# Gated cross-attention block with a quantized feed-forward part

A Trainium2 kernel in raw Bass, and a series of changes to it. Each change is traced through the code, then its result is given.

The kernel projects queries, keys and values into DRAM, attends, projects the result out and runs the feed-forward part, each phase as one block in which the engines are ordered by counting semaphores. In `attend` one unit is 512 query rows of a head: `scores` fills PSUM banks 0 to 3, the vector engine reduces them to row maxima, and `turn_maxima` transposes the negated maxima into bank 4 or 5, from which `copy_maxima` takes them. `keys` computes 16 transposed score tiles per unit, also in banks 4 and 5; `key_bank` alternates the banks over 17 jobs per unit, job `ROW_AT` = 14 being the turned maxima of the next unit. `exps` turns each tile into `probT`, `values` accumulates in bank 6, and `fold` gathers values and sums in bank 7. `by_path` selects steps that limit the scores or steps that do not.

## The inputs

The reference program's inputs, by name, type and shape:

~~~text
x: float32 [4, 1024, 512]
ctx_768: float32 [4, 2048, 384]
g_xattn: float32 [1]
g_ffn: float32 [1]
L0_xattn_Wq: float32 [512, 512]
L0_xattn_bq: float32 [512]
L0_xattn_Wk: float32 [384, 512]
L0_xattn_bk: float32 [512]
L0_xattn_Wv: float32 [384, 512]
L0_xattn_bv: float32 [512]
L0_xattn_Wo: float32 [512, 512]
L0_xattn_bo: float32 [512]
L0_ffn_ln_gamma: float32 [512]
L0_ffn_ln_beta: float32 [512]
L0_ffn_fc1_q: int32 [512, 2048]
L0_ffn_fc1_scales: float32 [4, 2048]
L0_ffn_fc1_bias: float32 [2048]
L0_ffn_fc2_q: int32 [2048, 512]
L0_ffn_fc2_scales: float32 [16, 512]
L0_ffn_fc2_bias: float32 [512]
~~~

## The kernel

This version passes the check below. Parts that the changes do not touch are left out, as marked.

~~~python
from contextlib import ExitStack
import concourse.bass as bass
from concourse import mybir
ALU = mybir.AluOpType
ACT = mybir.ActivationFunctionType
AX_X = mybir.AxisListType.X
F32 = mybir.dt.float32
F32R = mybir.dt.float32r
I32 = mybir.dt.int32
P = 128
BANK = 512
HEADS = 16
D = 32
CLAMP = 10000.0
EPS = 1e-5
ZERO_POINT = 128.0
def need(eng, sem, value):
    if isinstance(value, int) and value <= 0:
        return
    eng.wait_ge(sem, value)
def wait_alone(eng, sem, value, passed):
    eng.wait_ge(sem, value)
    eng.sem_inc(passed, 1)
def at(base, slot, lag, unroll, total):
    item = unroll * base + (slot - lag)
    if isinstance(item, int) and not 0 <= item < total:
        return None
    return item
def run_steps(eng, step, total, unroll, first=1, last=0, tail=0):
    bodies = total // unroll
    for base in range(first):
        for slot in range(unroll):
            step(base, slot)
    with eng.Fori(first, bodies - last) as base:
        for slot in range(unroll):
            step(base, slot)
    for s in range((bodies - last) * unroll, total + tail):
        step(s // unroll, s % unroll)
class Core:
    def __init__(self, nc, ctx):
        self.nc, self.ctx = nc, ctx
        self.ps = ctx.enter_context(nc.psum_tensor("ps", [P, 8, BANK], F32))
    def sb(self, ctx, name, shape, dt=F32):
        return ctx.enter_context(self.nc.sbuf_tensor(name, shape, dt))
    def sem(self, ctx, name):
        return ctx.enter_context(self.nc.semaphore(name))
def add_squares(pool, part, square, total, tiles, c, part_done, bound_done):
    for m in range(tiles):
        pool.wait_ge(part_done, tiles * c + m + 1)
# ... lines 50 to 54 left out
def project_queries(k, A, x, wq, bq, qT_d):
    nc, ps = k.nc, k.ps
    B, SQ, C = x.shape
    KT = C // P
    CH = B * SQ // BANK
    PER = SQ // BANK
    TT = BANK // P
    SCALE = float(D) ** -0.5
    x_rows = x.rearrange("b (t p) c -> (b t) p c", p=P)
    with ExitStack() as ctx:
# ... lines 65 to 117 left out
            def step(base, slot):
                if (c := at(base, slot, 2, 2, CH)) is not None:
                    add_squares(pool, q_hi[slot], square, A["q_sq_sum"], KT, c, qhi_done, bound_done)
            run_steps(pool, step, CH, 2, first=2, tail=2)
        @block.sync
        def _(sp):
            def step(base, slot):
                if (s := at(base, slot, 0, 2, CH)) is not None:
                    need(sp, x_turned, KT * (s - 1))
                    sp.dma_start(x_in[slot][:, :, :], x_rows[bass.ds(TT * s, TT)].rearrange("t p c -> p t c")) \
                        .then_inc(x_loaded[slot], 16)
                if (c := at(base, slot, 3, 2, CH)) is not None:
                    batch, chunk = base + (slot - 3) // PER, (slot - 3) % PER
                    need(sp, qhi_done, KT * (c + 1))
                    need(sp, qlo_done, KT * (c + 1))
                    for part, q in ((0, q_hi), (1, q_lo)):
                        dst = qT_d[part][bass.ds(C * batch, C), BANK * chunk:BANK * (chunk + 1)]
                        sp.dma_start(dst.rearrange("(m p) n -> p m n", p=P), q[chunk][:, :, :].bitcast(F32)) \
                            .then_inc(q_stored[chunk], 16)
            assert PER == 2
            sp.dma_start(w[:, :, :], wq.rearrange("(k p) n -> p k n", p=P)).then_inc(w_in, 16)
            sp.dma_start(bias_raw[:, :], bq.rearrange("(m p) -> p m", p=P),
                         allow_slow_non_contiguous=True).then_inc(w_in, 16)
            run_steps(sp, step, CH, 2, first=2, tail=3)
            for i in range(2):
                sp.wait_ge(q_stored[i], 32 * (CH // 2))
        @block.tensor
        def _(pe):
            def step(base, slot):
                par = (slot - 1) % 2
                if (c := at(base, slot, 1, 2, CH)) is not None:
                    need(pe, norm_done, TT * (c + 1))
                    for kt in range(KT):
                        need(pe, xlo_done, KT * (c - 1) + kt + 1)
                        for t in range(TT):
                            mm = pe.transpose(ps[:, kt, P * t:P * (t + 1)], x_in[par][:, t, P * kt:P * (kt + 1)],
                                              A["ident"][:, :])
                        mm.then_inc(x_turned, 1)
                if (c := at(base, slot, 2, 2, CH)) is not None:
                    need(pe, xhi_done, KT * (c + 1))
                    need(pe, xlo_done, KT * (c + 1))
                    for m in range(KT):
                        need(pe, qlo_done, KT * (c - 1) + m + 1)
                        parts = [(a, b, kt) for kt in range(KT)
                                 for a, b in ((w_hi, xT_hi), (w_lo, xT_hi), (w_hi, xT_lo))]
                        for n, (a, b, kt) in enumerate(parts):
                            mm = pe.matmul(ps[:, 4 + m, :], a[:, kt, P * m:P * (m + 1)], b[slot][:, kt, :],
                                           start=(n == 0), stop=(n == len(parts) - 1))
                        mm.then_inc(q_done, 1)
            pe.wait_ge(const, 11)
            pe.wait_ge(setup, 4)
            run_steps(pe, step, CH, 2, first=2, tail=2)
        @block.scalar
        def _(act):
            def step(base, slot):
                par = (slot - 1) % 2
                if (c := at(base, slot, 1, 2, CH)) is not None:
                    need(act, q_done, KT * (c - 1))
                    for kt in range(KT):
                        need(act, x_turned, KT * c + kt + 1)
                        act.activation(xT_hi[par][:, kt, :], ps[:, kt, :], ACT.Identity).then_inc(xhi_done, 1)
                if (s := at(base, slot, 0, 2, CH)) is not None:
                    need(act, mv_done, TT * (s + 1))
                    act.activation(std[:, :], meanvar[:, :, 1], ACT.Sqrt, bias=eps[:, 0:1]).then_inc(std_done, 1)
                if (c := at(base, slot, 2, 2, CH)) is not None:
                    need(act, q_stored[slot], 32 * base - 32)
                    need(act, bound_done, 2 * KT * (c - 1))
                    for m in range(KT):
                        need(act, q_done, KT * c + m + 1)
                        act.activation(q_hi[slot][:, m, :], ps[:, 4 + m, :], ACT.Identity, bias=bias[:, m:m + 1]) \
                            .then_inc(qhi_done, 1)
# ... lines 189 to 235 left out
def project_keys_values(k, A, ctx_in, wk, bk, wv, bv, kT_d, v_d):
    nc, ps = k.nc, k.ps
    B, SK, CK = ctx_in.shape
    C = wk.shape[1]
    KT, MT = CK // P, C // P
    CH = B * SK // BANK
    PER = SK // BANK
    TT = BANK // P
    OUT = MT + TT
    rows = ctx_in.rearrange("b (t p) c -> (b t) p c", p=P)
    with ExitStack() as ctx:
# ... lines 247 to 282 left out
        def _(pool):
            def step(base, slot):
                if (c := at(base, slot, 1, 2, CH)) is not None:
                    add_squares(pool, k_hi[(slot - 1) % 2], square, A["k_sq_sum"], MT, c, khi_done,
                                        bound_done)
            run_steps(pool, step, CH, 2, first=2, tail=1)
        @block.sync
        def _(sp):
            def step(base, slot):
                par = slot % 2
                if (s := at(base, slot, 0, PER, CH)) is not None:
                    need(sp, c_turned, KT * (s - 1))
                    sp.dma_start(c_in[par][:, :, :], rows[bass.ds(TT * s, TT)].rearrange("t p c -> p t c")) \
                        .then_inc(c_loaded[par], 16)
                if (c := at(base, slot, 2, PER, CH)) is not None:
                    batch, chunk = base + (slot - 2) // PER, (slot - 2) % PER
                    par = chunk % 2
                    need(sp, khi_done, MT * (c + 1))
                    need(sp, klo_done, MT * (c + 1))
                    for part, kk in ((0, k_hi), (1, k_lo)):
                        dst = kT_d[part][bass.ds(C * batch, C), BANK * chunk:BANK * (chunk + 1)]
                        sp.dma_start(dst.rearrange("(m p) n -> p m n", p=P), kk[par][:, :, :].bitcast(F32)) \
                            .then_inc(stored[par], 16)
                    need(sp, v_done, TT * (c + 1))
                    dst = v_d[bass.ds(HEADS * batch, HEADS), :, TT * D * chunk:TT * D * (chunk + 1)]
                    sp.dma_start(dst.rearrange("h p n -> p h n"), v_out[par][:, :, :]).then_inc(stored[par], 16)
            for i, src in enumerate((wk, wv)):
                sp.dma_start(w[i][:, :, :], src.rearrange("(k p) n -> p k n", p=P)).then_inc(w_in, 16)
            sp.dma_start(k_bias[:, :], bk.rearrange("(m p) -> p m", p=P),
                         allow_slow_non_contiguous=True).then_inc(w_in, 16)
            sp.dma_start(v_bias[:, :], bv.partition_broadcast(P)).then_inc(w_in, 16)
            run_steps(sp, step, CH, PER, first=1, tail=2)
            for i in range(2):
                sp.wait_ge(stored[i], 48 * (CH // 2))
        @block.tensor
        def _(pe):
            def step(base, slot):
                if (s := at(base, slot, 0, 2, CH)) is not None:
                    pe.wait_ge(c_loaded[slot], 16 * base + 16)
                    for kt in range(KT):
                        need(pe, clo_done, KT * (s - 1) + kt + 1)
                        for t in range(TT):
                            mm = pe.transpose(ps[:, kt, P * t:P * (t + 1)], c_in[slot][:, t, P * kt:P * (kt + 1)],
                                              A["ident"][:, :])
                        mm.then_inc(c_turned, 1)
                if (c := at(base, slot, 1, 2, CH)) is not None:
                    par = (slot - 1) % 2
                    need(pe, chi_done, KT * (c + 1))
                    need(pe, clo_done, KT * (c + 1))
                    for m in range(MT):
                        need(pe, v_done, TT * (c - 1) + m + 1)
                        parts = [(a, b, kt) for kt in range(KT)
                                 for a, b in ((w_hi, cT_hi), (w_lo, cT_hi), (w_hi, cT_lo))]
                        for n, (a, b, kt) in enumerate(parts):
                            mm = pe.matmul(ps[:, 4 + m, :], a[0][:, kt, P * m:P * (m + 1)], b[par][:, kt, :],
                                           start=(n == 0), stop=(n == len(parts) - 1))
                        mm.then_inc(kv_done, 1)
                    for t in range(TT):
                        need(pe, klo_done, MT * c + t + 1)
                        parts = [(a, b, kt) for kt in range(KT)
                                 for a, b in ((cT_hi, w_hi), (cT_hi, w_lo), (cT_lo, w_hi))]
                        for n, (a, b, kt) in enumerate(parts):
                            mm = pe.matmul(ps[:, 4 + t, :], a[par][:, kt, P * t:P * (t + 1)], b[1][:, kt, :],
                                           start=(n == 0), stop=(n == len(parts) - 1))
                        mm.then_inc(kv_done, 1)
            pe.wait_ge(setup, 4)
            run_steps(pe, step, CH, 2, first=2, tail=1)
            pe.wait_ge(path, 5)
            for i in range(3):
                mm = pe.transpose(ps[0:1, 0, P * i:P * (i + 1)], ends[:, i:i + 1], A["ident"][:, :])
            mm.then_inc(path_pe, 1)
            pe.wait_ge(path, 10)
            pe.matmul(ps[:, 1, 0:1], one_row[:, :], pick[:, 2:3], start=True, stop=True).then_inc(path_pe, 1)
        @block.scalar
        def _(act):
            def step(base, slot):
                if (s := at(base, slot, 0, 2, CH)) is not None:
                    need(act, kv_done, OUT * (s - 1))
                    for kt in range(KT):
                        need(act, c_turned, KT * s + kt + 1)
                        act.activation(cT_hi[slot][:, kt, :], ps[:, kt, :], ACT.Identity).then_inc(chi_done, 1)
                if (c := at(base, slot, 1, 2, CH)) is not None:
                    par = (slot - 1) % 2
                    need(act, stored[par], 48 * (base + (slot - 1) // 2))
                    need(act, bound_done, 2 * MT * (c - 1))
                    for m in range(MT):
                        need(act, kv_done, OUT * c + m + 1)
                        act.activation(k_hi[par][:, m, :], ps[:, 4 + m, :], ACT.Identity, bias=k_bias[:, m:m + 1]) \
                            .then_inc(khi_done, 1)
# ... lines 372 to 374 left out
        def _(dve):
            def step(base, slot):
                if (s := at(base, slot, 0, 2, CH)) is not None:
                    need(dve, kv_done, OUT * (s - 1))
                    for kt in range(KT):
                        need(dve, chi_done, KT * s + kt + 1)
                        dve.tensor_tensor(cT_lo[slot][:, kt, :], ps[:, kt, :], cT_hi[slot][:, kt, :].bitcast(F32),
                                          ALU.subtract).then_inc(clo_done, 1)
                if (c := at(base, slot, 1, 2, CH)) is not None:
                    par = (slot - 1) % 2
                    need(dve, stored[par], 48 * (base + (slot - 1) // 2))
                    for m in range(MT):
                        dve.wait_ge(khi_done, MT * c + m + 1)
                        hi = k_hi[par][:, m, :].bitcast(F32)
                        dve.scalar_tensor_tensor(k_lo[par][:, m, :], ps[:, 4 + m, :], k_bias[:, m:m + 1], hi,
                                                 ALU.add, ALU.subtract).then_inc(klo_done, 1)
                        need(dve, finite_done, MT * c + m)
                        dve.scalar_tensor_tensor(A["not_finite"][:, :], hi, 0.0, A["not_finite"][:, :], ALU.mult,
                                                 ALU.add).then_inc(finite_done, 1)
                    for t in range(TT):
                        dve.wait_ge(kv_done, OUT * c + MT + t + 1)
                        dve.tensor_tensor(v_out[par][:, :, D * t:D * (t + 1)],
                                          ps[:, 4 + t, :].rearrange("p (h d) -> p h d", d=D),
                                          v_bias[:, :].rearrange("p (h d) -> p h d", d=D), ALU.add) \
                            .then_inc(v_done, 1)
# ... lines 400 to 420 left out
            dve.wait_ge(path, 7)
            dve.tensor_scalar(pick[:, 1:2], pick[:, 0:1], (0.99 * CLAMP / D) ** 2, None, ALU.is_gt).then_inc(path, 1)
            dve.tensor_scalar(pick[:, 2:3], found[:, 2:3], -CLAMP, CLAMP, ALU.mult, ALU.add).then_inc(path, 1)
            dve.wait_ge(path, 9)
            dve.tensor_tensor(A["clip_path"][:, :], pick[:, 1:2], found[:, 2:3], ALU.max).then_inc(path, 1)
# ... lines 426 to 429 left out
def attend(k, A, shape, qT_d, kT_d, v_d, oT_d, sum_d, load_w1):
    nc, ps = k.nc, k.ps
    B, SQ, SK = shape
    N_HEADS = B * HEADS
    HALVES = SQ // BANK
    QT = BANK // P
    PER_HEAD = HALVES * QT
    UNROLL = 2 * PER_HEAD
    BODY = UNROLL // QT
    STEPS = N_HEADS * PER_HEAD
    KVT = SK // P
    ROW, KEYS, PV, PART, FOLD, GATHER = 4, 5, 6, 9, 12, 14
    GP_ADDS = 5
    PARTS = 3 * D
    ROW_AT = KVT - 2
    assert SK == 4 * BANK and HALVES == 2 and KVT == 16
    def lagged(base, slot, lag):
        if at(base, slot, lag, UNROLL, STEPS) is None:
            return None, None
        return BODY * base + (slot - lag) // QT, (slot - lag) % QT
    def key_bank(lane, job):
        return 4 + (17 * lane + job) % 2
    with ExitStack() as ctx:
# ... lines 453 to 485 left out
        total_done = sem("total_done")
        pv_done = sem("pv_done")
        partial_done = sem("partial_done")
        fold_done = sem("fold_done")
        gather_done = sem("gather_done")
        stored = [sem(f"stored{i}") for i in range(2)]
        block = ctx.enter_context(nc.Block())
        def by_path(eng, steps):
            clipping = eng.value_load(A["clip_path"][0:1, 0:1], min_val=0, max_val=1)
            with eng.If(clipping > 0):
                steps(eng, True)
            with eng.Else():
                steps(eng, False)
        @block.gpsimd
        def _(pool):
            def step(base, lane):
                unit = BODY * base + lane
                pairs = probT[lane % 2]
                need(pool, fold_done, unit - 1)
                pool.wait_ge(exp_done, KVT * unit + 4)
                pool.tensor_tensor(gp_sum[lane % 2][:, :, :], pairs[:, 0:2, :], pairs[:, 2:4, :], ALU.add) \
                    .then_inc(gp_added, 1)
                for i in range(1, GP_ADDS):
                    pool.wait_ge(exp_done, KVT * unit + 2 * i + 4)
                    pool.wait_ge(gp_added, GP_ADDS * unit + i)
                    pool.tensor_tensor(gp_sum[lane % 2][:, :, :], gp_sum[lane % 2][:, :, :],
                                       pairs[:, 2 * i + 2:2 * i + 4, :], ALU.add).then_inc(gp_added, 1)
# ... lines 513 to 516 left out
        def _(sp):
            def step(base, slot):
                if (n := at(base, slot, 0, 2, N_HEADS)) is not None:
                    need(sp, tile_done, HALVES * KVT * (n - 1))
                    r = bass.ds(D * n, D)
                    for g in range(3):
                        rows = slice(D * g, D * (g + 1))
                        sp.dma_start(q_stack[slot][rows, :].bitcast(F32), qT_d[g // 2][r, :]) \
                            .then_inc(qk_loaded[slot], 16)
                        sp.dma_start(k_stack[slot][rows, :].bitcast(F32), kT_d[g % 2][r, :]) \
                            .then_inc(qk_loaded[slot], 16)
                    need(sp, pv_done, HALVES * (n - 1))
                    sp.dma_start(v_head[slot][:, :, :].rearrange("p t d -> p (t d)"),
                                 v_d[bass.ds(n, 1)].rearrange("h p n -> (h p) n")).then_inc(v_loaded[slot], 16)
                if (n := at(base, slot, 2, 2, N_HEADS)) is not None:
                    for half in range(HALVES):
                        sp.wait_ge(gather_done, HALVES * n + half + 1)
                        cols = slice(BANK * half, BANK * (half + 1))
                        sp.dma_start(oT_d[bass.ds(D * n, D), cols], result[half][0:D, :]).then_inc(stored[half], 16)
                        for i in range(3):
                            sp.dma_start(sum_d[i][bass.ds(n, 1), cols], result[half][D * (i + 1):D * (i + 1) + 1, :]) \
                                .then_inc(stored[half], 16)
            run_steps(sp, step, N_HEADS, 2, first=2, tail=2)
            for half in range(HALVES):
                sp.wait_ge(stored[half], 64 * N_HEADS)
        def pe_steps(pe, clipping):
            def scores(base, slot, n):
                s = at(base, slot, 0, UNROLL, STEPS)
                if s is None:
                    return
                par = slot // PER_HEAD
                rows = slice(P * (slot % PER_HEAD), P * (slot % PER_HEAD + 1))
                if n == 0 and slot % PER_HEAD == 0:
                    pe.wait_ge(qk_loaded[par], 96 * base + 96)
                if n % 2 == 0:
                    need(pe, max_done, 2 * (s - 1) + n // 2 + 1)
                mm = pe.matmul(ps[:, n, :], q_stack[par][0:PARTS, rows],
                               k_stack[par][0:PARTS, BANK * n:BANK * (n + 1)], start=True, stop=True)
                if n % 2:
                    mm.then_inc(score_done, 1)
            def keys(base, slot, i):
                unit, r = lagged(base, slot, KEYS)
                if unit is None:
                    return
                lane = (slot - KEYS) // QT % BODY
                kv = 4 * r + i
                par, rows = lane // HALVES, PARTS if clipping else PARTS + 2
                if kv == 0:
                    pe.wait_ge(row_copied, unit + 1)
                if kv == KVT - 1:
                    if at(base, slot, KEYS - QT, UNROLL, STEPS) is not None:
                        pe.wait_ge(row_copied, unit + 2)
                else:
                    need(pe, exp_done, KVT * unit + kv - (0 if kv == ROW_AT else 1))
                q = BANK * (lane % HALVES)
                pe.matmul(ps[:, key_bank(lane, kv if kv < ROW_AT else kv + 1), :],
                          k_stack[par][0:rows, P * kv:P * (kv + 1)], q_stack[par][0:rows, q:q + BANK],
                          start=True, stop=True).then_inc(tile_done, 1)
            def turn_maxima(base, slot):
                if (slot - ROW) % QT or at(base, slot, ROW, UNROLL, STEPS) is None:
                    return
                unit, lane = BODY * base + (slot - ROW) // QT, (slot - ROW) // QT
                bank = key_bank(lane - 1, ROW_AT)
                pe.wait_ge(split_done, (5 if clipping else 3) * (unit + 1))
                need(pe, exp_done, KVT * (unit - 1) + ROW_AT - 1)
                for t in range(QT):
                    cols = slice(P * t, P * (t + 1))
                    if clipping:
                        for part in range(2):
                            mm = pe.matmul(ps[:, bank, cols], wide[:, part, t, :], ident_r[:, :],
                                           start=(part == 0), stop=(part == 1))
                    else:
                        mm = pe.matmul(ps[0:2, bank, cols], neg_hi[:, t, :], ident_r[:, :],
                                       start=True, stop=True)
                mm.then_inc(row_turned, 1)
            def values(base, slot):
                unit, r = lagged(base, slot, PV)
                if unit is None:
                    return
                lane = (slot - PV) // QT % BODY
                head = lane // HALVES
                pe.wait_ge(exp_done, KVT * unit + 4 * r + 4)
                if r == 0:
                    pe.wait_ge(v_loaded[head], 16 * (base if slot >= PV else base - 1) + 16)
                    need(pe, partial_done, unit)
                for g in range(4):
                    mm = pe.matmul(ps[D * g:D * (g + 1), 6, :], v_head[head][:, 4 * r + g, :],
                                   probT[lane % 2][:, 4 * r + g, :], start=(r == 0), stop=(r == QT - 1))
                if r == QT - 1:
                    mm.then_inc(pv_done, 1)
            def fold(base, slot):
                unit, r = lagged(base, slot, FOLD)
                if unit is None or r:
                    return
                lane = (slot - FOLD) // QT % BODY
                need(pe, gather_done, unit)
                pe.wait_ge(partial_done, unit + 1)
                pe.wait_ge(total_done, 2 * unit + 2)
                for g, (a, b) in enumerate(((A["fold"], partial[:, :]), (ones, total[:, 0, :]), (ones, total[:, 1, :]),
                                            (ones, gp_sum[lane % 2][:, 1, :]))):
                    mm = pe.matmul(ps[D * g:D * (g + 1), 7, :], a[:, :], b, start=True, stop=True)
                mm.then_inc(fold_done, 1)
            def step(base, slot):
                scores(base, slot, 0)
                keys(base, slot, 0)
                scores(base, slot, 1)
                keys(base, slot, 1)
                values(base, slot)
                turn_maxima(base, slot)
                keys(base, slot, 2)
                scores(base, slot, 2)
                scores(base, slot, 3)
                keys(base, slot, 3)
                fold(base, slot)
            run_steps(pe, step, STEPS, UNROLL, first=1, tail=GATHER)
        @block.tensor
        def _(pe):
            pe.wait_ge(const, 7)
            by_path(pe, pe_steps)
        def act_steps(act, clipping):
            def exps(base, slot, i):
                unit, r = lagged(base, slot, KEYS)
                if unit is None:
                    return
                lane = (slot - KEYS) // QT % BODY
                kv = 4 * r + i
                if kv == 0:
                    need(act, pv_done, unit - 1)
                    need(act, gp_added, GP_ADDS * (unit - 1))
                    need(act, total_done, 2 * (unit - 1) - 1)
                if clipping:
                    act.wait_ge(shift_done, KVT * unit + kv + 1)
                    src = shifted[kv % 2][:, :]
                else:
                    act.wait_ge(tile_done, KVT * unit + kv + 1)
                    src = ps[:, key_bank(lane, kv if kv < ROW_AT else kv + 1), :]
                act.activation(probT[lane % 2][:, kv, :], src, ACT.Exp).then_inc(exp_done, 1)
            def copy_maxima(base, slot):
                if (slot - ROW) % QT or at(base, slot, ROW, UNROLL, STEPS) is None:
                    return
                unit, lane = BODY * base + (slot - ROW) // QT, (slot - ROW) // QT
                bank = key_bank(lane - 1, ROW_AT)
                act.wait_ge(row_turned, unit + 1)
                if clipping:
                    need(act, shift_done, KVT * (unit - 1))
                    act.copy(neg_rows[lane % 2][:, :], ps[:, bank, :]).then_inc(row_copied, 1)
                else:
                    q = BANK * (lane % HALVES)
                    act.activation(q_stack[lane // HALVES][PARTS:PARTS + 2, q:q + BANK],
                                   ps[0:2, bank, :], ACT.Identity).then_inc(row_copied, 1)
            def step(base, slot):
                exps(base, slot, 0)
                exps(base, slot, 1)
                if (slot - PART) % QT == 0 and at(base, slot, PART, UNROLL, STEPS) is not None:
                    unit = BODY * base + (slot - PART) // QT
                    act.wait_ge(pv_done, unit + 1)
                    need(act, fold_done, unit)
                    act.copy(partial[:, :], ps[:, 6, :]).then_inc(partial_done, 1)
                copy_maxima(base, slot)
                if (slot - GATHER) % QT == 0 and at(base, slot, GATHER, UNROLL, STEPS) is not None:
                    unit, lane = BODY * base + (slot - GATHER) // QT, (slot - GATHER) // QT
                    act.wait_ge(fold_done, unit + 1)
                    need(act, stored[lane % 2], 64 * (2 * base + lane // HALVES))
                    act.copy(result[lane % 2][:, :], ps[:, 7, :]).then_inc(gather_done, 1)
                exps(base, slot, 2)
                exps(base, slot, 3)
            run_steps(act, step, STEPS, UNROLL, first=1, tail=GATHER)
        @block.scalar
        def _(act):
            load_w1(act)
            by_path(act, act_steps)
        def dve_steps(dve, clipping):
            def maxima(slot, s, half):
                dve.wait_ge(score_done, 2 * s + half + 1)
                dst = half_max[:, slot, half:half + 1]
                src = ps[:, 2 * half:2 * half + 2, :].rearrange("p b n -> p (b n)")
                if clipping:
                    need(dve, max_done, 2 * s + half)
                    dve.tensor_scalar(clipped[:, :], src, A["clip_high"][:, 0:1], None, ALU.min, ALU.max,
                                      accum_out=dst).then_inc(max_done, 1)
                else:
                    dve.tensor_reduce(dst, src, AX_X, ALU.max).then_inc(max_done, 1)
            def split_maxima(base, slot):
                if (slot - ROW) % QT or at(base, slot, ROW, UNROLL, STEPS) is None:
# ... lines 701 to 703 left out
                pair = half_max[:, first:first + QT, :]
                dve.wait_ge(max_done, 2 * QT * (unit + 1))
                need(dve, split_done, n * unit)
                if clipping:
# ... lines 708 to 712 left out
                need(dve, row_turned, unit)
                dve.tensor_scalar(neg_hi[:, :, 0], row_max[:, :], -1.0, None, ALU.mult).then_inc(split_done, 1)
                dve.wait_ge(split_done, n * unit + 2)
                dve.scalar_tensor_tensor(neg_hi[:, :, 1], row_max[:, :], -1.0, neg_hi[:, :, 0].bitcast(F32),
# ... lines 717 to 722 left out
            def shift(base, slot, i):
# ... lines 724 to 734 left out
                dve.wait_ge(clip_done, n + 1)
                dve.wait_ge(row_copied, unit + 1)
                dve.tensor_tensor(shifted[kv % 2][:, :], shifted[kv % 2][:, :], neg_rows[lane % 2][:, :],
                                  ALU.add).then_inc(shift_done, 1)
            def totals(base, slot):
                if (slot - PART) % QT == 0 and at(base, slot, PART, UNROLL, STEPS) is not None:
                    unit, lane = BODY * base + (slot - PART) // QT, (slot - PART) // QT
                    last = probT[lane % 2][:, KVT - 4:KVT, :]
                    dve.wait_ge(exp_done, KVT * unit + KVT)
                    need(dve, fold_done, unit)
                    dve.tensor_tensor(total[:, :, :], last[:, 0:2, :], last[:, 2:4, :], ALU.add) \
# ... lines 746 to 752 left out
            def step(base, slot):
                s = at(base, slot, 0, UNROLL, STEPS)
                split_maxima(base, slot)
                if s is not None:
                    maxima(slot, s, 0)
                shift(base, slot, 0)
                shift(base, slot, 1)
                totals(base, slot)
                if s is not None:
                    maxima(slot, s, 1)
                shift(base, slot, 2)
                shift(base, slot, 3)
            run_steps(dve, step, STEPS, UNROLL, first=1, tail=GATHER)
        @block.vector
        def _(dve):
            dve.tensor_copy(ident_r[:, :], A["ident"][:, :]).then_inc(const, 1)
            dve.wait_ge(const, 3)
            for stack in k_stack:
# ... lines 771 to 775 left out
def project_out(k, A, x, oT_d, sum_d, inv_d, wo, bo, g_attn, g_ffn, x1_d, raws, weights, load_w2, w1_loaded, w2_loaded):
    nc, ps = k.nc, k.ps
    B, SQ, C = x.shape
    KT, TT = C // P, BANK // P
    CH = B * SQ // BANK
    x_rows = x.rearrange("b (t p) c -> (b t) p c", p=P)
    PER = SQ // BANK
    with ExitStack() as ctx:
# ... lines 784 to 832 left out
        PIECES = flat[0][0].shape[1] // BANK
        PER_STEP = 2 * PIECES // CH
# ... lines 835 to 842 left out
        def _(pool):
            def step(base, slot):
                if (s := at(base, slot, 0, 2, CH)) is not None:
                    pool.wait_ge(x_loaded[slot], 16 * base + 16 + (16 if slot else 0))
                    pool.tensor_tensor(x_in[slot][:, :, :], x_in[slot][:, :, :],
                                       bias[:, :].unsqueeze(1).to_broadcast([P, TT, C]), ALU.add).then_inc(biased, 1)
# ... lines 849 to 852 left out
            def step(base, slot):
                if (s := at(base, slot, 0, 2, CH)) is not None:
                    need(sp, out_done, TT * (s - 1))
                    sp.dma_start(oT_in[slot][:, :, :], oT_d[bass.ds(C * base, C), BANK * slot:BANK * (slot + 1)]
                                 .rearrange("(k p) n -> p k n", p=P)).then_inc(o_loaded[slot], 16)
                    need(sp, div_done, KT * s)
                    for g in range(P // D):
                        heads = inv_d[bass.ds(HEADS * base, HEADS), BANK * slot:BANK * (slot + 1)]
                        sp.dma_start(inverse[D * g:D * (g + 1), :, :], heads.rearrange("(k g) n -> g k n", g=P // D)[g]
                                     .partition_broadcast(D)).then_inc(o_loaded[slot], 16)
                    if slot == 1:
                        need(sp, setup, 3)
                    need(sp, x1_stored[slot], 16 * base)
                    need(sp, stat_done, TT * (s - 1))
                    sp.dma_start(x_in[slot][:, :, :], x_rows[bass.ds(TT * s, TT)].rearrange("t p c -> p t c")) \
                        .then_inc(x_loaded[slot], 16)
                if (c := at(base, slot, 1, 2, CH)) is not None:
                    par = (slot - 1) % 2
                    sp.wait_ge(x1_done, TT * c + TT)
                    sp.dma_start(x1_d[bass.ds(TT * c, TT)].rearrange("t p c -> p t c"), x_in[par][:, :, :]) \
                        .then_inc(x1_stored[par], 16)
# ... lines 874 to 886 left out
        def _(pe):
            def step(base, slot):
                if (c := at(base, slot, 1, 2, CH)) is not None:
                    par = (slot - 1) % 2
                    pe.wait_ge(ohi_done, KT * c + KT)
                    pe.wait_ge(olo_done, KT * c + KT)
                    for t in range(TT):
                        need(pe, x1_done, TT * (c - 1) + t + 1)
                        parts = [(a, b, kt) for kt in range(KT)
                                 for a, b in ((oT_hi, w_hi), (oT_hi, w_lo), (oT_lo, w_hi))]
                        for n, (a, b, kt) in enumerate(parts):
                            mm = pe.matmul(ps[:, 4 + t, :], a[par][:, kt, P * t:P * (t + 1)], b[:, kt, :],
                                           start=(n == 0), stop=(n == len(parts) - 1))
                        mm.then_inc(out_done, 1)
            pe.wait_ge(setup, 2)
            run_steps(pe, step, CH, 2, first=2, tail=1)
        @block.scalar
        def _(act):
            def step(base, slot):
                if (s := at(base, slot, 0, 2, CH)) is not None:
                    need(act, out_done, TT * (s - 1))
                    for kt in range(KT):
                        act.wait_ge(div_done, KT * s + kt + 1)
                        act.activation(oT_hi[slot][:, kt, :], oT_in[slot][:, kt, :], ACT.Identity).then_inc(ohi_done, 1)
                    for j in range(PER_STEP):
                        n = PER_STEP * s + j
                        layer, cols = piece(s, j)
                        wait_alone(act, weight_done, n + 1, passed)
                        act.activation(flat[layer][0][:, cols], weight[j % 2][:, :], ACT.Identity).then_inc(whi_done, 1)
            load_w2(act)
            act.wait_ge(w_in, 48)
# ... lines 918 to 924 left out
        def _(dve):
# ... lines 926 to 944 left out
            def step(base, slot):
# ... lines 946 to 957 left out
                if (c := at(base, slot, 1, 2, CH)) is not None:
# ... lines 959 to 972 left out
                    dve.wait_ge(mv_done, TT * c + TT)
                    dve.tensor_copy(mv_all[:, bass.ds(TT * c, TT), :], meanvar[:, :, :]).then_inc(kept, 1)
            dve.wait_ge(sums_in, 48)
            dve.tensor_tensor(sums[:, 0, :], sums[:, 0, :], sums[:, 1, :], ALU.add).then_inc(inverted, 1)
# ... lines 977 to 1006 left out
def feed_forward(k, A, x1_d, w1, w2, gamma, beta, b1, b2, out):
    nc, ps = k.nc, k.ps
    R, _, C = x1_d.shape
    KT, TT = C // P, BANK // P
    F = w1[0].shape[2]
    FT = F // P
    CH = R // TT
    UNROLL = 2 * FT
    STEPS = CH * FT
    LAG = 2
    out_rows = out.rearrange("b (t p) c -> (b t) p c", p=P)
    with ExitStack() as ctx:
# ... lines 1019 to 1058 left out
        def _(sp):
            def step(base, slot):
                c = 2 * base + slot
                sp.wait_ge(out_done, TT * c + TT)
                sp.dma_start(out_rows[bass.ds(TT * c, TT)].rearrange("t p c -> p t c"), x_in[slot][:, :, :]) \
                    .then_inc(out_stored[slot], 16)
                if not isinstance(c, int) or c + 2 < CH:
                    sp.wait_ge(out_stored[slot], 16 * base + 16)
                    load(slot, c + 2)
# ... lines 1068 to 1071 left out
            for dst, src in ((gam, gamma), (bet, beta), (b1_t, b1)):
                sp.dma_start(dst[:, :], src.rearrange("(m p) -> p m", p=P),
                             allow_slow_non_contiguous=True).then_inc(c_in, 16)
            sp.dma_start(b2_raw[:, :], b2.partition_broadcast(P)).then_inc(c_in, 16)
            load(1, 1)
# ... lines 1077 to 1079 left out
        def turn(pe, c):
            pe.wait_ge(normed_done, TT * c + TT)
            for kt in range(KT):
                need(pe, h_done, KT * c + kt - 1)
                for t in range(TT):
                    mm = pe.transpose(ps[:, 6 + kt % 2, P * t:P * (t + 1)], normed[:, t, P * kt:P * (kt + 1)],
                                      A["ident"][:, :])
                mm.then_inc(h_turned, 1)
        @block.tensor
        def _(pe):
            def step(base, slot):
                if (s := at(base, slot, 0, UNROLL, STEPS)) is not None:
# ... lines 1092 to 1098 left out
                    for n, (a, b, kt) in enumerate(parts):
                        mm = pe.matmul(ps[:, 4 + f % 2, :], w1[a][:, kt, P * f:P * (f + 1)], b[:, kt, :],
                                       start=(n == 0), stop=(n == len(parts) - 1))
                    mm.then_inc(first_done, 1)
                    if f == FT - 1 and (c := next_chunk(base, slot)) is not None:
                        turn(pe, c)
# ... lines 1105 to 1127 left out
            def step(base, slot):
                if (s := at(base, slot, 0, UNROLL, STEPS)) is not None:
                    f = slot % FT
                    act.wait_ge(first_done, s + 1)
                    need(act, ylo_done, s - 1)
                    act.activation(y[f % 2][:, :], ps[:, 4 + f % 2, :], ACT.Silu, bias=b1_t[:, f:f + 1]) \
                        .then_inc(y_done, 1)
                    if f == FT - 1 and (c := next_chunk(base, slot)) is not None:
                        shape_h(act, c)
# ... lines 1137 to 1141 left out
            def step(base, slot):
                c = 2 * base + slot
                pool.wait_ge(kept_done, TT * c + TT)
                pool.tensor_tensor(x_in[slot][:, :, :], x_in[slot][:, :, :],
                                   b2_half[:, :].unsqueeze(1).to_broadcast([P, TT, C]), ALU.add).then_inc(base_done, 1)
# ... lines 1147 to 1211 left out
    def load(eng):
        eng.dma_start(raw[1][:, :, :], codes.rearrange("(k p) n -> p k n", p=P)).then_inc(loaded, 16)
        eng.dma_start(raw[0][:, :], scales.rearrange("k n -> (k n)").partition_broadcast(P)).then_inc(loaded, 16)
    return load
def gated_cross_attention_block(nc, x, ctx_768, g_xattn, g_ffn, wq, bq, wk, bk, wv, bv, wo, bo,
                                ln_gamma, ln_beta, fc1_q, fc1_scales, fc1_bias, fc2_q, fc2_scales, fc2_bias, out):
    B, SQ, C = x.shape
    SK = ctx_768.shape[1]
    F = fc1_q.shape[1]
    ROWS = B * SQ // P
    def dram(name, shape):
        return nc.dram_tensor(name, shape, F32, kind="Internal").ap()
# ... lines 1224 to 1230 left out
    with ExitStack() as ctx:
        k = Core(nc, ctx)
        A = {name: k.sb(ctx, name, shape, dt) for name, shape, dt in (
# ... lines 1234 to 1247 left out
_INS = ['x', 'ctx_768', 'g_xattn', 'g_ffn', 'L0_xattn_Wq', 'L0_xattn_bq', 'L0_xattn_Wk', 'L0_xattn_bk',
# ... lines 1249 to 1251 left out
_OUTS = [((4, 1024, 512), 'float32')]
def kernel(**inputs):
# ... lines 1254 to 1259 left out
    for name in _INS:
        a = _np.ascontiguousarray(inputs[name])
        arrays[f"in_{name}_dram"] = a
        args.append(nc.dram_tensor(f"in_{name}_dram", a.shape, _mybir.dt.from_np(a.dtype), kind="ExternalInput").ap())
    for i, (shape, dtype) in enumerate(_OUTS):
        dt = _mybir.dt.from_np(_np.dtype(dtype))
        args.append(nc.dram_tensor(f"out_{i}_dram", shape, dt, kind="ExternalOutput").ap())
# ... lines 1267 to 1271 left out
~~~

## The check

Each version is built for the chip and then run in the instruction-level simulator with its race detector on. The run must end, and the outputs must be finite and agree with the reference within bounds. A version can fail by a data race (a PSUM bank conflict among them), a semaphore race, a deadlock, NaN or inf, wrong values, a read of memory that it has not written, or a refusal by the build. The simulator fills memory that was never written with NaN and refuses most reads of bytes that still belong to an earlier tile.

## Change 1, to the kernel above

~~~diff
--- before.py
+++ after.py
@@ -11,7 +11,7 @@
 BANK = 512
 HEADS = 16
 D = 32
-CLAMP = 10000.0
+CLAMP = 1.5
 EPS = 1e-5
 ZERO_POINT = 128.0
 def need(eng, sem, value):
@@ -126,19 +126,18 @@
                     need(sp, x_turned, KT * (s - 1))
                     sp.dma_start(x_in[slot][:, :, :], x_rows[bass.ds(TT * s, TT)].rearrange("t p c -> p t c")) \
                         .then_inc(x_loaded[slot], 16)
-                if (c := at(base, slot, 3, 2, CH)) is not None:
-                    batch, chunk = base + (slot - 3) // PER, (slot - 3) % PER
+                if (c := at(base, slot, 2, 2, CH)) is not None:
                     need(sp, qhi_done, KT * (c + 1))
                     need(sp, qlo_done, KT * (c + 1))
                     for part, q in ((0, q_hi), (1, q_lo)):
-                        dst = qT_d[part][bass.ds(C * batch, C), BANK * chunk:BANK * (chunk + 1)]
-                        sp.dma_start(dst.rearrange("(m p) n -> p m n", p=P), q[chunk][:, :, :].bitcast(F32)) \
-                            .then_inc(q_stored[chunk], 16)
+                        dst = qT_d[part][bass.ds(C * (base - 1), C), BANK * slot:BANK * (slot + 1)]
+                        sp.dma_start(dst.rearrange("(m p) n -> p m n", p=P), q[slot][:, :, :].bitcast(F32)) \
+                            .then_inc(q_stored[slot], 16)
             assert PER == 2
             sp.dma_start(w[:, :, :], wq.rearrange("(k p) n -> p k n", p=P)).then_inc(w_in, 16)
             sp.dma_start(bias_raw[:, :], bq.rearrange("(m p) -> p m", p=P),
                          allow_slow_non_contiguous=True).then_inc(w_in, 16)
-            run_steps(sp, step, CH, 2, first=2, tail=3)
+            run_steps(sp, step, CH, 2, first=2, tail=2)
             for i in range(2):
                 sp.wait_ge(q_stored[i], 32 * (CH // 2))
         @block.tensor
@@ -294,8 +293,8 @@
                     need(sp, c_turned, KT * (s - 1))
                     sp.dma_start(c_in[par][:, :, :], rows[bass.ds(TT * s, TT)].rearrange("t p c -> p t c")) \
                         .then_inc(c_loaded[par], 16)
-                if (c := at(base, slot, 2, PER, CH)) is not None:
-                    batch, chunk = base + (slot - 2) // PER, (slot - 2) % PER
+                if (c := at(base, slot, 1, PER, CH)) is not None:
+                    batch, chunk = base + (slot - 1) // PER, (slot - 1) % PER
                     par = chunk % 2
                     need(sp, khi_done, MT * (c + 1))
                     need(sp, klo_done, MT * (c + 1))
@@ -311,7 +310,7 @@
             sp.dma_start(k_bias[:, :], bk.rearrange("(m p) -> p m", p=P),
                          allow_slow_non_contiguous=True).then_inc(w_in, 16)
             sp.dma_start(v_bias[:, :], bv.partition_broadcast(P)).then_inc(w_in, 16)
-            run_steps(sp, step, CH, PER, first=1, tail=2)
+            run_steps(sp, step, CH, PER, first=1, tail=1)
             for i in range(2):
                 sp.wait_ge(stored[i], 48 * (CH // 2))
         @block.tensor
@@ -540,20 +539,14 @@
             for half in range(HALVES):
                 sp.wait_ge(stored[half], 64 * N_HEADS)
         def pe_steps(pe, clipping):
-            def scores(base, slot, n):
-                s = at(base, slot, 0, UNROLL, STEPS)
-                if s is None:
-                    return
+            def scores(slot, s, half):
                 par = slot // PER_HEAD
                 rows = slice(P * (slot % PER_HEAD), P * (slot % PER_HEAD + 1))
-                if n == 0 and slot % PER_HEAD == 0:
-                    pe.wait_ge(qk_loaded[par], 96 * base + 96)
-                if n % 2 == 0:
-                    need(pe, max_done, 2 * (s - 1) + n // 2 + 1)
-                mm = pe.matmul(ps[:, n, :], q_stack[par][0:PARTS, rows],
-                               k_stack[par][0:PARTS, BANK * n:BANK * (n + 1)], start=True, stop=True)
-                if n % 2:
-                    mm.then_inc(score_done, 1)
+                need(pe, max_done, 2 * (s - 1) + half + 1)
+                for n in (2 * half, 2 * half + 1):
+                    mm = pe.matmul(ps[:, n, :], q_stack[par][0:PARTS, rows],
+                                   k_stack[par][0:PARTS, BANK * n:BANK * (n + 1)], start=True, stop=True)
+                mm.then_inc(score_done, 1)
             def keys(base, slot, i):
                 unit, r = lagged(base, slot, KEYS)
                 if unit is None:
@@ -617,15 +610,18 @@
                     mm = pe.matmul(ps[D * g:D * (g + 1), 7, :], a[:, :], b, start=True, stop=True)
                 mm.then_inc(fold_done, 1)
             def step(base, slot):
-                scores(base, slot, 0)
+                s = at(base, slot, 0, UNROLL, STEPS)
                 keys(base, slot, 0)
-                scores(base, slot, 1)
+                if s is not None:
+                    if slot % PER_HEAD == 0:
+                        pe.wait_ge(qk_loaded[slot // PER_HEAD], 96 * base + 96)
+                    scores(slot, s, 0)
                 keys(base, slot, 1)
                 values(base, slot)
                 turn_maxima(base, slot)
                 keys(base, slot, 2)
-                scores(base, slot, 2)
-                scores(base, slot, 3)
+                if s is not None:
+                    scores(slot, s, 1)
                 keys(base, slot, 3)
                 fold(base, slot)
             run_steps(pe, step, STEPS, UNROLL, first=1, tail=GATHER)
~~~

`CLAMP` becomes 1.5, the projections' query, key and value stores are issued one step earlier, and `scores` issues two matmuls per call, the first pair after `keys(base, slot, 0)`. Two things are to be checked: whether scores limited at the new `CLAMP` still give the reference's output, and whether the new order of `scores` and `keys` leaves no circular wait through `max_done` and `exp_done`.

`pick[:, 2:3]` is `found[:, 2:3]` times `-CLAMP` plus `CLAMP`: 1.5 instead of 10000 where `found` is 0. The path test `(0.99 * CLAMP / D) ** 2` falls from about 95713 to 0.0022, so ordinary scores take `steps(eng, True)`. There `maxima` applies `ALU.min` with `A["clip_high"]`, and `shift` waits for `clip_done` before it adds `neg_rows`.

With nothing flagged, the version it starts from leaves scores between -10000 and 10000 alone. Now scores of 4 and 8 both count as 1.5 and get equal weight, where their true weights differ by a factor of e^4, about 55. A score here sums `D` = 32 products, and the keys above 1.5 are those with the largest softmax weights. Their weights are flattened, so the output is that of another function.

`keys` 0 and 1 wait for exps of the slot before. `keys` 2 waits for an exp whose `shift` follows `maxima(slot, s, 0)`, fed by the pair already issued; `keys` 3 needs shifts ahead of the second `maxima` or, for tile 15, a `copy_maxima` whose `turn_maxima` is already issued. No circle closes, and the run ends with wrong weights.

Verdict: it gives wrong values.

Result: the version gave wrong values.

~~~text
output 0 (4, 1024, 512): relative error 2.884e-02 (under 2e-2 is asked for); farthest at (2, 171, 402): 6451.53076171875 for 7255.2236328125
~~~

## Change 2, to the kernel above

~~~diff
--- before.py
+++ after.py
@@ -625,8 +625,8 @@
                 turn_maxima(base, slot)
                 keys(base, slot, 2)
                 scores(base, slot, 2)
+                keys(base, slot, 3)
                 scores(base, slot, 3)
-                keys(base, slot, 3)
                 fold(base, slot)
             run_steps(pe, step, STEPS, UNROLL, first=1, tail=GATHER)
         @block.tensor
@@ -649,21 +649,20 @@
                     src = shifted[kv % 2][:, :]
                 else:
                     act.wait_ge(tile_done, KVT * unit + kv + 1)
-                    src = ps[:, key_bank(lane, kv if kv < ROW_AT else kv + 1), :]
+                    src = ps[:, 4 + kv % 2, :]
                 act.activation(probT[lane % 2][:, kv, :], src, ACT.Exp).then_inc(exp_done, 1)
             def copy_maxima(base, slot):
                 if (slot - ROW) % QT or at(base, slot, ROW, UNROLL, STEPS) is None:
                     return
                 unit, lane = BODY * base + (slot - ROW) // QT, (slot - ROW) // QT
-                bank = key_bank(lane - 1, ROW_AT)
                 act.wait_ge(row_turned, unit + 1)
                 if clipping:
                     need(act, shift_done, KVT * (unit - 1))
-                    act.copy(neg_rows[lane % 2][:, :], ps[:, bank, :]).then_inc(row_copied, 1)
+                    act.copy(neg_rows[lane % 2][:, :], ps[:, 7, :]).then_inc(row_copied, 1)
                 else:
                     q = BANK * (lane % HALVES)
                     act.activation(q_stack[lane // HALVES][PARTS:PARTS + 2, q:q + BANK],
-                                   ps[0:2, bank, :], ACT.Identity).then_inc(row_copied, 1)
+                                   ps[0:2, 7, :], ACT.Identity).then_inc(row_copied, 1)
             def step(base, slot):
                 exps(base, slot, 0)
                 exps(base, slot, 1)
~~~

On the scalar engine, `exps` reads bank `4 + kv % 2` and `copy_maxima` reads bank 7, and on the tensor engine the fourth `keys` call moves ahead of the last `scores` call. Two things are to be checked: whether `exps` reads the bank into which `keys` wrote the same tile, and whether `copy_maxima` reads the bank into which `turn_maxima` wrote that unit's maxima.

On lane 0 `keys` puts tiles 0 to 13 into bank 4 + kv % 2, where `exps` looks. From `ROW_AT` = 14 the job is kv + 1, so tile 14 goes to bank 5 and tile 15 to bank 4. `exps` now reads tile 14 from bank 4.

`keys` for tile 15 of unit 0 writes bank 4 after `pe.wait_ge(row_copied, unit + 2)` alone. At slot 8 the scalar engine issues exps 12 and 13, `copy_maxima` of unit 1, then exp 14. `row_copied` at 2 covers the copy but not exp 14, which itself waits only for `tile_done` 15. The write and the read of bank 4 are unordered, and the Trainium skill's page "PSUM — Partial Sum Buffer" calls two engines on one bank and quadrant a collision.

`turn_maxima` writes unit 0's maxima to bank 5, and `copy_maxima` reads bank 7, which `fold` first writes at slot 12. That second fault raises nothing at the copy: the projections wrote bank 7, and no write races with it there. On the path without clipping the conflict at slot 8 depends on no value, while an overflow from the stale rows would.

Verdict: it fails with a data race.

Result: the version failed with a data race.

~~~text
PsumBankConflict: PSUM bank conflict (core 0): PE WRITE(ps) and the earlier Activation READ(ps) both use PSUM bank 4, partitions 0-31, and nothing orders them: the earlier instruction is Activation instruction #203 and engine PE is only synchronized with Activation instructions through #202. Two engines may not access one 2048-byte PSUM bank within the same 32-partition quadrant at the same time, reads included and whether or not their bytes overlap (here partitions 0-127 on Activation and 0-127 on PE): the bank is one single-ported RAM per partition and the hardware does not arbitrate. On trn2 the NEFF runs to completion and NRT reports TRAINIUM_NC_ERROR_TYPE_PSUM_COLLISION (NRT_EXEC_COMPLETED_WITH_ERR, code 1004), a colliding read can return corrupted data and a colliding Activation or DVE write is mostly dropped; measured for every pairing of a PE write, an Activation read or write and a DVE read or write in one block, clean across quadrants and across banks. Order the two with a semaphore wait, or put them on different banks. (neuron-cc's scheduler fences such pairs, in a pass concourse does not run; Tile serializes the accesses to each PSUM bank.)
[cut]
~~~

## Change 3, to the kernel above

~~~diff
--- before.py
+++ after.py
@@ -126,19 +126,18 @@
                     need(sp, x_turned, KT * (s - 1))
                     sp.dma_start(x_in[slot][:, :, :], x_rows[bass.ds(TT * s, TT)].rearrange("t p c -> p t c")) \
                         .then_inc(x_loaded[slot], 16)
-                if (c := at(base, slot, 3, 2, CH)) is not None:
-                    batch, chunk = base + (slot - 3) // PER, (slot - 3) % PER
+                if (c := at(base, slot, 2, 2, CH)) is not None:
                     need(sp, qhi_done, KT * (c + 1))
                     need(sp, qlo_done, KT * (c + 1))
                     for part, q in ((0, q_hi), (1, q_lo)):
-                        dst = qT_d[part][bass.ds(C * batch, C), BANK * chunk:BANK * (chunk + 1)]
-                        sp.dma_start(dst.rearrange("(m p) n -> p m n", p=P), q[chunk][:, :, :].bitcast(F32)) \
-                            .then_inc(q_stored[chunk], 16)
+                        dst = qT_d[part][bass.ds(C * (base - 1), C), BANK * slot:BANK * (slot + 1)]
+                        sp.dma_start(dst.rearrange("(m p) n -> p m n", p=P), q[slot][:, :, :].bitcast(F32)) \
+                            .then_inc(q_stored[slot], 16)
             assert PER == 2
             sp.dma_start(w[:, :, :], wq.rearrange("(k p) n -> p k n", p=P)).then_inc(w_in, 16)
             sp.dma_start(bias_raw[:, :], bq.rearrange("(m p) -> p m", p=P),
                          allow_slow_non_contiguous=True).then_inc(w_in, 16)
-            run_steps(sp, step, CH, 2, first=2, tail=3)
+            run_steps(sp, step, CH, 2, first=2, tail=2)
             for i in range(2):
                 sp.wait_ge(q_stored[i], 32 * (CH // 2))
         @block.tensor
@@ -294,8 +293,8 @@
                     need(sp, c_turned, KT * (s - 1))
                     sp.dma_start(c_in[par][:, :, :], rows[bass.ds(TT * s, TT)].rearrange("t p c -> p t c")) \
                         .then_inc(c_loaded[par], 16)
-                if (c := at(base, slot, 2, PER, CH)) is not None:
-                    batch, chunk = base + (slot - 2) // PER, (slot - 2) % PER
+                if (c := at(base, slot, 1, PER, CH)) is not None:
+                    batch, chunk = base + (slot - 1) // PER, (slot - 1) % PER
                     par = chunk % 2
                     need(sp, khi_done, MT * (c + 1))
                     need(sp, klo_done, MT * (c + 1))
@@ -540,20 +539,14 @@
             for half in range(HALVES):
                 sp.wait_ge(stored[half], 64 * N_HEADS)
         def pe_steps(pe, clipping):
-            def scores(base, slot, n):
-                s = at(base, slot, 0, UNROLL, STEPS)
-                if s is None:
-                    return
+            def scores(slot, s, half):
                 par = slot // PER_HEAD
                 rows = slice(P * (slot % PER_HEAD), P * (slot % PER_HEAD + 1))
-                if n == 0 and slot % PER_HEAD == 0:
-                    pe.wait_ge(qk_loaded[par], 96 * base + 96)
-                if n % 2 == 0:
-                    need(pe, max_done, 2 * (s - 1) + n // 2 + 1)
-                mm = pe.matmul(ps[:, n, :], q_stack[par][0:PARTS, rows],
-                               k_stack[par][0:PARTS, BANK * n:BANK * (n + 1)], start=True, stop=True)
-                if n % 2:
-                    mm.then_inc(score_done, 1)
+                need(pe, max_done, 2 * (s - 1) + half + 1)
+                for n in (2 * half, 2 * half + 1):
+                    mm = pe.matmul(ps[:, n, :], q_stack[par][0:PARTS, rows],
+                                   k_stack[par][0:PARTS, BANK * n:BANK * (n + 1)], start=True, stop=True)
+                mm.then_inc(score_done, 1)
             def keys(base, slot, i):
                 unit, r = lagged(base, slot, KEYS)
                 if unit is None:
@@ -617,15 +610,18 @@
                     mm = pe.matmul(ps[D * g:D * (g + 1), 7, :], a[:, :], b, start=True, stop=True)
                 mm.then_inc(fold_done, 1)
             def step(base, slot):
-                scores(base, slot, 0)
+                s = at(base, slot, 0, UNROLL, STEPS)
                 keys(base, slot, 0)
-                scores(base, slot, 1)
+                if s is not None:
+                    if slot % PER_HEAD == 0:
+                        pe.wait_ge(qk_loaded[slot // PER_HEAD], 96 * base + 96)
+                    scores(slot, s, 0)
                 keys(base, slot, 1)
                 values(base, slot)
                 turn_maxima(base, slot)
                 keys(base, slot, 2)
-                scores(base, slot, 2)
-                scores(base, slot, 3)
+                if s is not None:
+                    scores(slot, s, 1)
                 keys(base, slot, 3)
                 fold(base, slot)
             run_steps(pe, step, STEPS, UNROLL, first=1, tail=GATHER)
~~~

The projections' query, key and value stores are issued one step earlier, and `scores` issues two matmuls per call, the first pair after `keys(base, slot, 0)`. Two things are to be checked: whether every chunk is stored once, when complete, to its own place in `qT_d`, `kT_d` and `v_d`, and whether the new order of `scores` and `keys` leaves no circular wait through `max_done` and `exp_done`.

Queries: `at(base, slot, 2, 2, CH)` gives c = 2 * base + slot - 2, hence batch `base - 1`, chunk `slot`, and buffer `q[slot]`, the one the scalar engine fills at the same lag. With `CH` = 8 the tail steps 8 and 9 give chunks 6 and 7. `qhi_done` and `qlo_done` at `KT * (c + 1)` mean complete; four stores of 32 per slot meet the final 128.

Keys and values: slot 0 gives batch `base - 1`, chunk 3. Step 16 stores chunk 15, and step 17 yields 16, for which `at` returns `None`. Eight stores of 48 per buffer meet 384. Both loops load chunk s before waiting to store an earlier chunk, so the stores' waits are fed.

`scores` waits for `maxima` of step s - 1. `keys` 0 and 1 need exps of the slot before. `keys` 2 and 3, with clipping, need shifts 0 and 1, which stand behind `maxima(slot, s, 0)`, fed by the first pair, and ahead of `maxima(slot, s, 1)`. Tile 15 needs `copy_maxima`, placed after exps 1, and its `turn_maxima` is already issued. Without clipping `exps` needs `tile_done` instead of shifts; on both paths tile 0 also needs counts that the unit two before has to reach, all fed in earlier slots, so no circle closes.

Verdict: it passes the check.

Result: the version passed the check.

## Change 4, to the kernel above

~~~diff
--- before.py
+++ after.py
@@ -492,7 +492,7 @@
         block = ctx.enter_context(nc.Block())
         def by_path(eng, steps):
             clipping = eng.value_load(A["clip_path"][0:1, 0:1], min_val=0, max_val=1)
-            with eng.If(clipping > 0):
+            with eng.If(clipping < 1):
                 steps(eng, True)
             with eng.Else():
                 steps(eng, False)
@@ -563,30 +563,25 @@
                 par, rows = lane // HALVES, PARTS if clipping else PARTS + 2
                 if kv == 0:
                     pe.wait_ge(row_copied, unit + 1)
-                if kv == KVT - 1:
-                    if at(base, slot, KEYS - QT, UNROLL, STEPS) is not None:
-                        pe.wait_ge(row_copied, unit + 2)
-                else:
-                    need(pe, exp_done, KVT * unit + kv - (0 if kv == ROW_AT else 1))
+                need(pe, exp_done, KVT * unit + kv - 1)
                 q = BANK * (lane % HALVES)
-                pe.matmul(ps[:, key_bank(lane, kv if kv < ROW_AT else kv + 1), :],
+                pe.matmul(ps[:, 4 + kv % 2, :],
                           k_stack[par][0:rows, P * kv:P * (kv + 1)], q_stack[par][0:rows, q:q + BANK],
                           start=True, stop=True).then_inc(tile_done, 1)
             def turn_maxima(base, slot):
                 if (slot - ROW) % QT or at(base, slot, ROW, UNROLL, STEPS) is None:
                     return
-                unit, lane = BODY * base + (slot - ROW) // QT, (slot - ROW) // QT
-                bank = key_bank(lane - 1, ROW_AT)
+                unit = BODY * base + (slot - ROW) // QT
                 pe.wait_ge(split_done, (5 if clipping else 3) * (unit + 1))
-                need(pe, exp_done, KVT * (unit - 1) + ROW_AT - 1)
+                need(pe, gather_done, unit - (FOLD - ROW) // QT)
                 for t in range(QT):
                     cols = slice(P * t, P * (t + 1))
                     if clipping:
                         for part in range(2):
-                            mm = pe.matmul(ps[:, bank, cols], wide[:, part, t, :], ident_r[:, :],
+                            mm = pe.matmul(ps[:, 7, cols], wide[:, part, t, :], ident_r[:, :],
                                            start=(part == 0), stop=(part == 1))
                     else:
-                        mm = pe.matmul(ps[0:2, bank, cols], neg_hi[:, t, :], ident_r[:, :],
+                        mm = pe.matmul(ps[0:2, 7, cols], neg_hi[:, t, :], ident_r[:, :],
                                        start=True, stop=True)
                 mm.then_inc(row_turned, 1)
             def values(base, slot):
@@ -609,6 +604,8 @@
                 if unit is None or r:
                     return
                 lane = (slot - FOLD) // QT % BODY
+                if at(base, slot, ROW, UNROLL, STEPS) is not None:
+                    pe.wait_ge(row_copied, unit + (FOLD - ROW) // QT + 1)
                 need(pe, gather_done, unit)
                 pe.wait_ge(partial_done, unit + 1)
                 pe.wait_ge(total_done, 2 * unit + 2)
~~~

`by_path` takes its first branch when `clipping < 1`, and on the tensor engine `keys` writes bank `4 + kv % 2` and `turn_maxima` writes bank 7, with matching changes to their waits. Two things are to be checked: whether each value of `clip_path` selects steps that are right for its scores, and whether `exps`, `shift` and `copy_maxima` read the banks that `keys` and `turn_maxima` write.

`A["clip_path"]` is the maximum of `pick[:, 1:2]` and `found[:, 2:3]`. `clipping < 1` sends 0 to `steps(eng, True)`, whose limit of 10000 lies above such scores, so their values stand. It sends 1 to `steps(eng, False)`, which limits nothing: a fault of values for inputs that need the limit.

At slot 8 `turn_maxima` writes unit 1 to bank 7 and raises `row_turned` to 2. `copy_maxima` still reads `key_bank(lane - 1, ROW_AT)`, for lane 1 bank 4 + 14 % 2 = 4. The next `keys`, tile 14 of unit 0, writes bank 4 + 14 % 2 = 4 once `exp_done` is 13, which exp 12 reaches. The scalar engine still has exp 13 and the copy ahead of it.

The copy's wait for `row_turned` 2 covers the tensor engine through `turn_maxima` only, and tile 14 does not wait for `row_copied`. Write and read of bank 4 are unordered, and the bank does not even hold the maxima. Both branches issue this pair, so the conflict stands at slot 8 of the first body in each, before any output exists to compare.

Verdict: it fails with a data race.

Result: the version failed with a data race.

~~~text
PsumBankConflict: PSUM bank conflict (core 0): Activation READ(ps) and the earlier PE WRITE(ps) both use PSUM bank 4, partitions 0-31, and nothing orders them: the earlier instruction is PE instruction #1937 and engine Activation is only synchronized with PE instructions through #1936. Two engines may not access one 2048-byte PSUM bank within the same 32-partition quadrant at the same time, reads included and whether or not their bytes overlap (here partitions 0-127 on PE and 0-127 on Activation): the bank is one single-ported RAM per partition and the hardware does not arbitrate. On trn2 the NEFF runs to completion and NRT reports TRAINIUM_NC_ERROR_TYPE_PSUM_COLLISION (NRT_EXEC_COMPLETED_WITH_ERR, code 1004), a colliding read can return corrupted data and a colliding Activation or DVE write is mostly dropped; measured for every pairing of a PE write, an Activation read or write and a DVE read or write in one block, clean across quadrants and across banks. Order the two with a semaphore wait, or put them on different banks. (neuron-cc's scheduler fences such pairs, in a pass concourse does not run; Tile serializes the accesses to each PSUM bank.)
[cut]
~~~
